# A change to a kernel

A Trainium2 kernel in raw Bass. Each change is traced through the code before it is run; then its result is given, and at the end why.

## The inputs

From the reference program:

~~~python
kernel_name = 'mk_adaln_attn_ffn_d1_seqx_r8_ce6c6a'
~~~

The reference program's inputs, by name, type and shape:

~~~text
x: float32 [32, 32, 512]
itok_B_0_15: int32 [32]
itok_B_78_3631: int32 [32]
L0_cond_weights: float32 [16, 32, 32]
L0_attn_Wq: float32 [512, 4096]
L0_attn_bq: float32 [4096]
L0_attn_Wk: float32 [512, 4096]
L0_attn_bk: float32 [4096]
L0_attn_Wv: float32 [512, 4096]
L0_attn_bv: float32 [4096]
L0_attn_Wo: float32 [4096, 512]
L0_attn_bo: float32 [512]
L0_attn_gq: float32 [4096]
L0_attn_gk: float32 [4096]
L0_cond2_log_dt: float32 [32]
L0_cond2_C: float32 [32, 64, 2]
L0_cond2_log_A_real: float32 [32, 64]
L0_cond2_A_imag: float32 [32, 64]
L0_cond2_D: float32 [32]
L0_ffn_gate: float32 [8, 16]
L0_ffn_kernel: float32 [512, 512]
L0_ffn_bias: float32 [512]
L0_ffn_lora_A: float32 [16, 32, 512]
L0_ffn_lora_B: float32 [16, 512, 32]
L0_ffn_lora_A_shared: float32 [32, 512]
L0_ffn_lora_B_shared: float32 [512, 32]
~~~

## The kernel

This version passes the check below. Parts that the changes do not touch are left out, as marked.

~~~python
import itertools
from contextlib import ExitStack
import concourse.bass as bass
from concourse import mybir
F32 = mybir.dt.float32
F32R = mybir.dt.float32r
I32 = mybir.dt.int32
ALU = mybir.AluOpType
ACT = mybir.ActivationFunctionType
AX_X = mybir.AxisListType.X
P = 128
BATCH, SEQ, FEAT = 32, 32, 512
TOK = BATCH * SEQ
HEADS, HD = 32, 128
# ... lines 15 to 21 stand in the diff
QUAD = 4
NQ = HEADS // QUAD
OCT = 8
PAIR_BANK = (2, 4, 0, 6)
PV_BANK = (2, 3, 0, 1)
# ... lines 27 to 29 left out
NCOND, NLORA, RANK = 16, 16, 32
NSTATE = 64
CL, CA = 32, FEAT // 32
# ... lines 33 to 38 left out
MAGIC = 12582912.0
PI_F32 = 3.1415925
LN2_HI, LN2_LO = 0.693359375, -2.12194440e-4
# ... lines 42 to 47 stand in the diff
                  lora_as, lora_bs, kpad, v_scr, a_scr, b_scr, bs_scr, out):
    ctx = ExitStack()
    with ctx:
        def sb(name, shape, dt=F32, scope=ctx):
            return scope.enter_context(nc.sbuf_tensor(name, shape, dt))
        def sem(name):
            return ctx.enter_context(nc.semaphore(name))
        def overlay(*lots):
            made = []
            for n, lot in enumerate(lots):
# ... lines 58 to 63 left out
        def bank(n, width=512):
            return psum[:, n * 512:n * 512 + width]
        ident = sb("ident", [P, P])
        ones = sb("ones", [P, P])
        params = sb("params", [P, 9, 32])
# ... lines 69 to 81 left out
        PARAM = dict(bq=0, bk=1, gq=2, gk=3, bv=4, log_a=5, a_im=6, c_re=7, c_im=8)
# ... lines 83 to 87 left out
        (toep1,), (at_hi0, at_lo0), (mix_hi, mix_lo) = overlay(
            [("toep1", [P, 16, 512], F32)],
            [("at_hi0", [P, OCT, HALF], F32R), ("at_lo0", [P, OCT, HALF], F32R)],
            [("mix_hi", [P, KC, TOK], F32R), ("mix_lo", [P, KC, TOK], F32R)])
# ... lines 92 to 165 left out
        w_raw, w_hi, w_lo = (w_raw0, w_raw1), (w_hi0, w_hi1), (w_lo0, w_lo1)
        small = sb("small", [P, 16, 32])
        SM = {n: i for i, n in enumerate("log_dt dt ea xr th den rden thx ex t0 t1 er ei nr ni t2".split())}
        SM["cr2"], SM["ci2"] = SM["xr"], SM["th"]
        def sm(name, lo=0, hi=P):
            return small[lo:hi, SM[name], :]
        x_in = [sem(f"x_in{n}") for n in range(4)]
        cond_in, prm_in, c_in, misc_in = sem("cond_in"), sem("prm_in"), sem("c_in"), sem("misc_in")
# ... lines 174 to 180 stand in the diff
        mix_mm, mixhi_ok, mixlo_ok, mixf_ok = (sem(n) for n in ("mix_mm", "mixhi_ok", "mixlo_ok", "mixf_ok"))
        t_ok, t3_ok, thi_ok, tlo_ok = sem("t_ok"), sem("t3_ok"), sem("thi_ok"), sem("tlo_ok")
        gqk_ok = sem("gqk_ok")
        w_in = [sem("w_in0"), sem("w_in1")]
        ws_start, ws_ok, whi_ok, wlo_ok = (sem(n) for n in ("ws_start", "ws_ok", "whi_ok", "wlo_ok"))
        p1_mm, p2_mm, p3_mm, p4_mm, p5_mm, p6_mm, p7_mm = (sem(f"p{n}_mm") for n in range(1, 8))
        p1_ok, c11_ok, u2_ok, u3_ok, u4_ok, c12_ok, c22_ok, c21_ok = (
            sem(n) for n in ("p1_ok", "c11_ok", "u2_ok", "u3_ok", "u4_ok", "c12_ok", "c22_ok", "c21_ok"))
# ... lines 189 to 236 left out
        block = ctx.enter_context(nc.Block())
        @block.sync
        def _(sp):
            def load_x(n):
                sp.dma_start(x_nat[:, 2 * n:2 * n + 2, :], x_rows[:, 2 * n:2 * n + 2, :]).then_inc(x_in[n], 16)
            sp.dma_start(cond_nat[:], cond_w.rearrange("n c d -> n (c d)")).then_inc(cond_in, 16)
            load_x(0)
            load_x(2)
            def load_qk(h, slot):
# ... lines 246 to 254 stand in the diff
            for q in range(4):
                sp.dma_start(las_nat[quadrant(q)], lora_as.rearrange("r (c q f) -> q r c f", q=4, f=32)[q]).then_inc(las_in, 16)
            for h in range(2, 6):
                sp.wait_ge(wlo_ok, h - 1)
                load_qk(h, h % 2)
            sp.wait_ge(lora_tr, 2)
            for c in range(KC):
# ... lines 262 to 266 left out
            with sp.Fori(3, HEADS // 2) as i:
                for j in range(2):
                    sp.wait_ge(wlo_ok, i * 2 + (j - 1))
                    load_qk(i * 2 + j, j)
            def load_v(t, block):
                cols = (2 * t + block // 2) * 512
                k = slice(2 * (block % 2), 2 * (block % 2) + 2)
                sp.dma_start(wv_raw[:, block], wv_cols[:, k, cols:cols + 512]).then_inc(wv_in[block], 16)
            def spill(t, part, done, groups=slice(0, HG)):
                sp.dma_start(v_scr[t, :, part, 512 * groups.start:512 * groups.stop],
                             v_sb[:, part, groups, :].rearrange("p g n -> p (g n)")).then_inc(done, 16)
            def load_o(m, part):
                quad = 2 * GROUP_ORDER[m] + part
                tile = (wo_raw_a, wo_raw_b)[part]
                sp.dma_start(tile[:], wo_rows[:, quad * QUAD:quad * QUAD + QUAD, :]).then_inc(wo_in[part], 16)
# ... lines 282 to 286 left out
            sp.wait_ge(tlo_ok, 4)
            for block in range(4):
                load_v(0, block)
            for t in range(3):
# ... lines 291 to 308 left out
                for pair in range(2):
                    sp.wait_ge(vc21_ok, 2 * t + pair + 1)
# ... lines 311 to 374 left out
        @block.gpsimd
        def _(pool):
# ... lines 377 to 379 left out
            gp.iota(cond_no[:], [[0, 1]], base=0, channel_multiplier=1,
# ... lines 381 to 384 left out
            gp.affine_select(out=ident[:], in_=ident[:], compare_op=ALU.not_equal, fill=1.0, base=0,
                             pattern=[[-1, P]], channel_multiplier=1).then_inc(const_ok, 1)
            def combine(h, slot, count, early=False):
# ... lines 388 to 394 stand in the diff
                pool.wait_ge(w_in[slot], count)
                gp.tensor_tensor(part("s1"), part("k1"), part("k2"), ALU.add).then_inc(done, 1)
                gp.tensor_tensor(part("s3"), part("q1"), part("k1"), ALU.subtract).then_inc(done, 1)
                pool.wait_ge(done, base + 2)
                gp.tensor_tensor(part("s2"), part("s1"), part("q1"), ALU.subtract).then_inc(done, 1)
                pool.wait_ge(done, base + 3)
                gp.tensor_tensor(part("s4"), part("q2"), part("s2"), ALU.subtract).then_inc(done, 1)
# ... lines 402 to 408 stand in the diff
                gp.tensor_tensor(b12, b22, b12, ALU.subtract).then_inc(t_ok, 1)
                pool.wait_ge(t_ok, 4 * n + 2)
# ... lines 411 to 423 stand in the diff
            def step(ins):
                count[0] += 1
                ins.then_inc(ssm, 1)
                pool.wait_ge(ssm, count[0])
            pool.wait_ge(prm_ok, 1)
# ... lines 429 to 435 stand in the diff
            def exp_reduce(x, k, poly):
                step(gp.tensor_scalar(x, x, 88.0, -87.0, ALU.min, ALU.max))
# ... lines 438 to 440 left out
                for part in (LN2_HI, LN2_LO):
                    step(gp.tensor_scalar(poly, k, -part, None, ALU.mult))
# ... lines 443 to 451 left out
            combine(2, 0, 64)
# ... lines 453 to 471 left out
            combine(8, 0, 160)
            step(gp.tensor_copy(sm("ex"), sm("xr")))
            exp_reduce(sm("ex"), sm("t0"), sm("t1"))
            combine(9, 1, 160)
            exp_series(sm("ex"), sm("t0"), sm("t1"))
            combine(10, 0, 192)
            combine(11, 1, 192)
            with pool.Fori(6, HEADS // 2) as i:
                for j in range(2):
                    combine(i * 2 + j, j, i * 32 + 32)
            def first_sums():
# ... lines 483 to 486 left out
                gp.tensor_tensor(s1, k1, k2, ALU.add).then_inc(vs_ok, 1)
                pool.wait_ge(vs_ok, 1)
# ... lines 489 to 495 stand in the diff
                pool.wait_ge(wvlo_ok, 2)
                gp.tensor_tensor(q2, q2, s2, ALU.subtract).then_inc(vs_ok, 1)
            def value_sums(t):
# ... lines 499 to 502 left out
                gp.tensor_tensor(q1, q1, k1, ALU.subtract).then_inc(vs_ok, 1)
# ... lines 504 to 507 left out
                gp.tensor_tensor(s2, k2, q1, ALU.subtract).then_inc(vs_ok, 1)
                pool.wait_ge(vs_ok, 4 * t + 3)
                pool.wait_ge(wvlo_ok, 7 * t + 2)
                gp.tensor_tensor(q2, q2, s2, ALU.subtract).then_inc(vs_ok, 1)
# ... lines 512 to 594 left out
            def mix_lora(which):
                terms = [0]
                for n in range(NLORA):
# ... lines 598 to 612 left out
                    if n > 0 or which == 1:
                        pool.wait_ge(lora, (2 * NLORA - 1) * which + 2 * n - (n > 0))
                    gp.tensor_tensor(term, weights, gates, ALU.mult).then_inc(lora, 1)
                    if n > 0:
                        pool.wait_ge(lora, (2 * NLORA - 1) * which + 2 * n)
# ... lines 618 to 625 left out
            pool.wait_ge(la_in, 16 * KC)
# ... lines 627 to 629 left out
            pool.wait_ge(lb_in, 16 * KC)
# ... lines 631 to 643 left out
        @block.tensor
        def _(pe):
            mm = nc.tensor.matmul
            def product3(out, terms, close=True):
                last = None
                for n, (lh, ll, rh, rl) in enumerate(terms):
                    mm(out, lh, rh, start=(n == 0), stop=False)
                    mm(out, lh, rl, start=False, stop=False)
                    last = mm(out, ll, rh, start=False, stop=(close and n == len(terms) - 1))
                return last
            def spin(n, tile, to):
                for _ in range(n):
                    mm(bank(to, P), tile, tile, start=True, stop=True)
            pe.wait_ge(zero_ok, 1)
            spin(3, mix_w[:, 0, :], 7)
# ... lines 659 to 669 stand in the diff
                    pe.wait_ge(mixlo_ok, n - 5)
                    if n == 6:
                        pe.wait_ge(mixf_ok, 1)
                for c in range(KC):
                    last = mm(bank(2 + n % 6)[:, P * c:P * c + P], x_nat[:, g, P * c:P * c + P],
                              mix_w[:, g, :], start=True, stop=True)
                last.then_inc(mix_mm, 1)
# ... lines 677 to 679 left out
            for n in range(9):
                last = nc.tensor.transpose(bank(1)[:, 32 * n:32 * n + 32], prm_nat[:, n, :], ident[0:32, 0:32])
            last.then_inc(prm_mm, 1)
            TOK1, TOK2 = slice(0, HALF), slice(HALF, TOK)
            K1, K2 = (0, 1), (2, 3)
            def product(n, block, slot, hi, lo, chunks, tok):
                last = None
                for i, c in enumerate(chunks):
                    wh = w_hi[slot][:, W[block], HD * i:HD * i + HD]
                    wl = w_lo[slot][:, W[block], HD * i:HD * i + HD]
                    mm(bank(n), wh, hi[:, c, tok], start=(i == 0), stop=False)
                    mm(bank(n), wh, lo[:, c, tok], start=False, stop=False)
                    last = mm(bank(n), wl, hi[:, c, tok], start=False, stop=(i == 1))
                return last
            def p1(slot):
                product(0, "q1", slot, mix_hi, mix_lo, K1, TOK1).then_inc(p1_mm, 1)
            def p2(slot):
                product(5, "q2", slot, mix_hi, mix_lo, K2, TOK1).then_inc(p2_mm, 1)
            def p3(slot):
                product(3, "s4", slot, mix_hi, mix_lo, K2, TOK2).then_inc(p3_mm, 1)
            def p4(slot):
                product(1, "k2", slot, t_hi, t_lo, K2, TOK1).then_inc(p4_mm, 1)
            def p5(slot):
                product(2, "s1", slot, t_hi, t_lo, K1, TOK1).then_inc(p5_mm, 1)
            def p6(slot):
                product(1, "s2", slot, t_hi, t_lo, K2, TOK2).then_inc(p6_mm, 1)
            def p7(slot):
# ... lines 707 to 713 stand in the diff
                    for b in range(BPG):
                        tok = slice(P * g + SEQ * b, P * g + SEQ * b + SEQ)
                        last = mm(bank(6)[quadrant(b), SEQ * g:SEQ * g + SEQ], qk_sb[:, slot, 0, tok],
                                  qk_sb[:, slot, 1, tok], start=True, stop=True, tile_position=(0, 32 * b))
                last.then_inc(s_mm, 1)
            def head_qk(h, slot):
                second = isinstance(h, int) and h == 1
                if second:
                    pe.wait_ge(wlo1_ok, 1)
                else:
                    pe.wait_ge(wlo_ok, h + 1)
                pe.wait_ge(p1_ok, h)
                p1(slot)
# ... lines 727 to 761 stand in the diff
                    head_qk(i * 2 + j, j)
            VALUE = ((mix_hi, mix_lo, K1, 0), (mix_hi, mix_lo, K2, 0), (t_hi, t_lo, K2, 1), (t_hi, t_lo, K1, 0),
                     (mix_hi, mix_lo, K2, 1), (t_hi, t_lo, K1, 1), (t_hi, t_lo, K2, 0))
            def value_pair(t, j, pair):
                hi, lo, chunks, half = VALUE[j]
                slot = (7 * t + j) % 4
                b = PAIR_BANK[(14 * t + 2 * j + pair) % 4]
                for n in range(2):
                    g = HG * half + 2 * pair + n
                    last = product3(bank(b + n), [(hi[:, c, P * g:P * g + P], lo[:, c, P * g:P * g + P],
                                                   ring_hi[slot][:, i, :], ring_lo[slot][:, i, :])
                                                  for i, c in enumerate(chunks)])
                last.then_inc(vp_mm, 1)
            def value(t):
                for j in range(7):
                    pe.wait_ge(wvlo_ok, 7 * t + j + 1)
# ... lines 778 to 792 stand in the diff
                        elif j == 0:
                            pe.wait_ge(vc22_ok, old)
# ... lines 795 to 807 left out
                        value_pair(t, j, pair)
# ... lines 809 to 811 left out
            def norm_sums():
                pe.wait_ge(k_sum, HEADS - 1)
                for b in range(BPG):
                    last = mm(bank(7, G * SEQ)[quadrant(b), :], ones[:, quadrant(b)],
                              sumsq[:, 1, :].rearrange("p (g b k) -> p b g k", g=G, b=BPG)[:, b], start=True, stop=True,
                              tile_position=(0, 32 * b))
                last.then_inc(vk_mm, 1)
                pe.wait_ge(q_sum, HEADS - 1)
                for g in range(G):
                    for b in range(BPG):
                        last = mm(bank(7)[quadrant(b), G * SEQ + g:G * SEQ + g + 1],
                                  sumsq[:, 0, P * g + SEQ * b:P * g + SEQ * b + SEQ],
                                  ones[:, 0:1], start=True, stop=True, tile_position=(0, 32 * b))
                last.then_inc(vq_mm, 1)
            for t in range(4):
                value(t)
            def attend(n):
# ... lines 829 to 838 left out
                for u in range(OCT):
                    part = (1 if u < QUAD else 0) + (2 if n == 0 else 0)
# ... lines 841 to 847 left out
                    for g in range(HG):
                        last = mm(bank(PV_BANK[u % 4])[:, P * g:P * g + P], v_sb[:, part, g, cols], p_blocks[:, u, g, :],
                                  start=True, stop=True)
                    last.then_inc(pv_mm, 1)
            def project_first(n):
# ... lines 853 to 855 left out
                for g in range(HG):
# ... lines 857 to 860 left out
                    tok = slice(P * g, P * g + P)
                    for h in range(QUAD):
                        mm(bank(4 + g), at_hi[:, h, tok], wo_hi_a[:, h, :], start=(h == 0), stop=False)
                        mm(bank(4 + g), at_hi[:, h, tok], wo_lo_a[:, h, :], start=False, stop=False)
                        last = mm(bank(4 + g), at_lo[:, h, tok], wo_hi_a[:, h, :], start=False, stop=False)
                last.then_inc(wo_half, 1)
            def project_second(n, g):
# ... lines 868 to 870 left out
                tok = slice(P * g, P * g + P)
                for h in range(QUAD):
                    mm(bank(4 + g), at_hi[:, QUAD + h, tok], wo_hi_b[:, h, :], start=False, stop=False)
                    mm(bank(4 + g), at_hi[:, QUAD + h, tok], wo_lo_b[:, h, :], start=False, stop=False)
                    last = mm(bank(4 + g), at_lo[:, QUAD + h, tok], wo_hi_b[:, h, :], start=False, stop=(h == QUAD - 1))
                last.then_inc(wo_mm, 1)
            for n in range(7):
                if n == 1:
                    pe.wait_ge(tab_ok, 1)
                    pe.wait_ge(alo_ok, OCT * n)
                    for h in range(SEQ):
                        i, q = h // 4, h % 4
                        last = mm(bank(0)[32 * q:32 * q + CA, CL * i:CL * i + CL], u_tab[:, :, 8 * q + i],
# ... lines 884 to 889 left out
            def transpose_x2(g):
# ... lines 891 to 893 left out
                for c in range(KC):
                    last = nc.tensor.transpose(bank(g % 4)[:, P * c:P * c + P], acc[:, g, P * c:P * c + P], ident[:, :])
# ... lines 896 to 909 left out
            def convolve(u):
# ... lines 911 to 917 left out
                for c in range(KC):
                    for q in range(BPG):
                        ch = 4 * u + q
                        last = mm(bank(2 + u % 2)[quadrant(q), P * c:FEAT], x2p[:, ch, c, :],
# ... lines 922 to 924 left out
            def turn(u):
# ... lines 926 to 929 left out
                for c in range(KC):
                    last = nc.tensor.transpose(bank(4 + u % 2)[:, P * c:P * c + P], y_tok[:, u % 2, P * c:P * c + P],
# ... lines 932 to 942 left out
            for j in range(G // 2):
                for c in range(KC):
                    for k in range(2):
                        g = 2 * j + k
                        last = mm(bank(0)[2 * RANK * k:2 * RANK * k + 2 * RANK, P * j:P * j + P], a_all[:, c, g, :],
                                  y_t[:, c, BPG * g:BPG * g + BPG, :], start=(c == 0), stop=(c == KC - 1),
                                  tile_position=(0, 64 * k))
            last.then_inc(ax_mm, 1)
# ... lines 951 to 954 left out
            for g in range(G):
# ... lines 956 to 967 left out
                mm(o, ax_lo[:, g, :], b_hi[:, g // 2, :], start=False, stop=True).then_inc(out_mm, 1)
        @block.scalar
        def _(act):
            sc = nc.scalar
# ... lines 972 to 979 left out
            sc.activation(probe[:], probe[:], ACT.Copy).then_inc(probe_done, 1)
            act.dma_start(prm_nat[:, 9, :], ssm_c.rearrange("h n two -> h (n two)")).then_inc(c_in, 16)
            for n, v in enumerate((bq, bk, gq, gk, bv)):
                act.dma_start(prm_nat[:, n, :], v.rearrange("(h d) -> h d", d=HD)).then_inc(prm_in, 16)
# ... lines 984 to 992 left out
            def split_hi(slot, lo, hi):
                return sc.activation(w_hi[slot][:, lo:hi, :].rearrange("p b n -> p (b n)"),
                                     w_raw[slot][:, lo + 1:hi + 1, :].rearrange("p b n -> p (b n)"), ACT.Copy)
            def mix_out(n):
                tok = slice(P * MIX_ORDER[n], P * MIX_ORDER[n] + P)
                act.wait_ge(mix_mm, n + 1)
                src = bank(2 + n % 6).rearrange("p (c t) -> p c t", c=KC)
                if n in MIXF_ACT:
# ... lines 1001 to 1011 stand in the diff
            sc.activation(params[:].rearrange("p n h -> p (n h)"), bank(1, 288), ACT.Copy).then_inc(prm_ok, 1)
            act.wait_ge(w_in[1], 32)
            split_hi(1, 0, 3).then_inc(whi1_ok, 1)
            def bias(name, h):
                return params[:, PARAM[name], bass.ds(here(h), 1)]
            def halves(n):
                return slice(HALF * n, HALF * n + HALF)
            def t_hi_out(n):
                chunks, tok = ((slice(0, 2), 0), (slice(0, 2), 1), (slice(2, 4), 1), (slice(2, 4), 0))[n]
                act.wait_ge(t_ok, 9 + n)
                act.wait_ge(t3_ok, n + 1)
                sc.activation(t_hi[:, chunks, halves(tok)], mix_f[:, chunks, halves(tok)], ACT.Copy).then_inc(thi_ok, 1)
            def extract(h):
# ... lines 1025 to 1046 stand in the diff
                if 2 <= j < 6:
                    order = (0, 0, 3, 1, 4, 2) if t == 0 else (0, 0, 3, 2, 4, 1)
                    act.wait_ge(vs_ok, 4 * t + order[j])
# ... lines 1050 to 1060 stand in the diff
            def head(h, slot, last_head=False):
                first = isinstance(h, int) and h == 0
                if not (isinstance(h, int) and h < 2):
                    extract(h - 2)
# ... lines 1065 to 1072 stand in the diff
                    split_value(0)
# ... lines 1074 to 1079 stand in the diff
                    sc.activation(sumsq[:, 0, :], qk_sb[:, slot, 0, :], ACT.Square).then_inc(q_sq, 1)
                else:
                    if not (isinstance(h, int) and h < 2):
                        act.wait_ge(q_sum, h - 1)
                    sc.activation(sq[:, 0, :], qk_sb[:, slot, 0, :], ACT.Square).then_inc(q_sq, 1)
                act.wait_ge(q_sq, h + 1)
                if first:
                    act.wait_ge(gqk_ok, 2)
                at = here(h)
                sc.activation(qk_sb[:, slot, 0, :], qk_sb[:, slot, 0, :], ACT.Copy,
# ... lines 1090 to 1092 left out
            with act.Fori(1, HEADS // 2 - 1) as i:
                for j in range(2):
                    head(i * 2 + j, j)
            head(HEADS - 2, 0)
# ... lines 1097 to 1103 stand in the diff
                b = PAIR_BANK[(14 * t + pair) % 4]
                sc.activation(v_sb[:, V_K1, 2 * pair:2 * pair + 2, :].rearrange("p g n -> p (g n)"), bank(b, 1024),
                              ACT.Copy).then_inc(v1_ok, 1)
            def exp_scores(n):
                act.wait_ge(soft, n * 6 + 3)
                sc.activation(sm_s[:], sm_s[:], ACT.Exp).then_inc(e_ok, 1)
            def attn_out(n):
                at_hi = attn(n)[0]
                for u in range(OCT):
                    act.wait_ge(pv_mm, OCT * n + u + 1)
                    h = OCT * UNITS[n][0] + u
                    sc.activation(at_hi[:, u, :], bank(PV_BANK[u % 4]), ACT.Identity,
                                  bias=params[:, PARAM["bv"], h:h + 1]).then_inc(ahi_ok, 1)
            def split_o(m, part):
                hi, raw = ((wo_hi_a, wo_raw_a), (wo_hi_b, wo_raw_b))[part]
                act.wait_ge(wo_in[part], m * 16 + 16)
                if m == 0:
                    act.wait_ge(vp_mm, 2 * (26 + 2 * part))
                sc.activation(hi[:].rearrange("p h n -> p (h n)"), raw[:].rearrange("p h n -> p (h n)"),
                              ACT.Copy).then_inc(wohi_ok, 1)
            def tables():
                act.wait_ge(ang_ok, 1)
                sc.activation(sm("thx"), sm("xr"), ACT.Tanh, scale=0.5).then_inc(fn_ok, 1)
                sc.activation(ang[:], ang[:], ACT.Sin).then_inc(fn_ok, 1)
# ... lines 1128 to 1135 stand in the diff
            act.wait_ge(norm, 1)
            sc.activation(var_k[:], inv_norm[:], ACT.Sqrt).then_inc(std_ok, 1)
            act.wait_ge(probe_done, 2)
            sc.activation(probe[:], probe[:], ACT.Exp).then_inc(probe_done, 1)
            for i in range(1, 28):
                t, j = i // 7, i % 7
                if j == 0:
                    split_value(i + 2)
# ... lines 1144 to 1151 stand in the diff
                    tables()
            split_o(0, 0)
            for n in range(8):
                if n == 1:
                    act.wait_ge(kern_mm, 1)
                    act.wait_ge(acc_set, G)
                    for q in range(4):
                        rows = slice(32 * q, 32 * q + CA)
                        last = sc.activation(k_sb[rows].rearrange("a h c -> a (h c)"), bank(0, 8 * CL)[rows, :], ACT.Copy)
                    last.then_inc(kern_ok, 1)
# ... lines 1162 to 1170 left out
            def x2_out(g):
                act.wait_ge(xt_mm, g + 1)
                sc.activation(x2p[:, :, :, BPG * g:BPG * g + BPG].rearrange("p s c b -> p c b s"),
                              bank(g % 4).rearrange("p (c b s) -> p c b s", c=KC, b=BPG), ACT.Copy).then_inc(x2p_ok, 1)
# ... lines 1175 to 1177 left out
            sc.activation(ffn_hi[:].rearrange("p c n -> p (c n)"), ffn_raw[:].rearrange("p c n -> p (c n)"),
                          ACT.Copy).then_inc(fhi_ok, 1)
            for u in range(8):
                act.wait_ge(turn_mm, u + 1)
                part = slice(4 * u, 4 * u + 4)
                turned = bank(4 + u % 2).rearrange("p (c s b) -> p c b s", c=KC, s=4)
                if u < 7:
                    sc.activation(y_hi[:, :, :, part], turned, ACT.Copy).then_inc(yhi_ok, 1)
                    sc.activation(y_t[:, :, :, part], turned, ACT.Copy).then_inc(yt_ok, 1)
                else:
                    sc.activation(y_t[:, :, :, part], turned, ACT.Copy).then_inc(yt_ok, 1)
                    sc.activation(y_hi[:, :, :, part], turned, ACT.Copy).then_inc(yhi_ok, 1)
                if u == 3:
                    act.wait_ge(b_in, 64)
                    sc.activation(b_hi[:].rearrange("p j n -> p (j n)"), b_all[:].rearrange("p j n -> p (j n)"),
                                  ACT.Copy).then_inc(bhi_ok, 1)
# ... lines 1194 to 1199 left out
            for k in range(2):
                sc.activation(half_groups(ax_hi, k), low_rank(k), ACT.Copy).then_inc(axhi_ok, 1)
        @block.vector
        def _(dve):
            v = nc.vector
            v.memset(mix_w[:], 0.0).then_inc(zero_ok, 1)
# ... lines 1206 to 1213 left out
            v.tensor_scalar(onehot[:], cond_f[:], cond_no[:, 0:1], None, ALU.is_equal).then_inc(hot_ok, 1)
            def split_lo(h, slot):
                dve.wait_ge(whi_ok, h)
# ... lines 1217 to 1231 stand in the diff
                dve.wait_ge(mixhi_ok, n + 1)
                v.tensor_tensor(mix_lo[:, :, tok], src, mix_hi[:, :, tok].bitcast(F32), ALU.subtract).then_inc(mixlo_ok, 1)
                if n not in MIXF_ACT:
                    v.tensor_copy(mix_f[:, :, tok], src).then_inc(mixf_ok, 1)
# ... lines 1236 to 1238 left out
                                  for chunks in (slice(0, 2), slice(2, 4)) for i in range(2))
            dve.wait_ge(mixf_ok, 4)
# ... lines 1241 to 1248 stand in the diff
            v.tensor_tensor(b21, b21, b22, ALU.subtract).then_inc(t3_ok, 1)
            def halves(n):
                return slice(HALF * n, HALF * n + HALF)
            CH1, CH2 = slice(0, 2), slice(2, 4)
            def t_low(n):
                chunks, tok = ((CH1, 0), (CH1, 1), (CH2, 1), (CH2, 0))[n]
                dve.wait_ge(thi_ok, n + 1)
                v.tensor_tensor(t_lo[:, chunks, halves(tok)], mix_f[:, chunks, halves(tok)],
                                t_hi[:, chunks, halves(tok)].bitcast(F32), ALU.subtract).then_inc(tlo_ok, 1)
            def post(n, h, slot):
                q1, q2 = (qk_sb[:, slot, 0, halves(i)] for i in range(2))
                k1, k2 = (qk_sb[:, slot, 1, halves(i)] for i in range(2))
                if n == "c11":
                    dve.wait_ge(p1_ok, h + 1)
                    dve.wait_ge(p2_mm, h + 1)
# ... lines 1264 to 1277 stand in the diff
                    dve.wait_ge(c12_ok, h + 1)
# ... lines 1279 to 1289 stand in the diff
                if not (isinstance(h, int) and h == 1):
                    dve.wait_ge(total, h - 1)
                v.tensor_tensor(sumsq[:, m, :], sumsq[:, m, :], sq[:, m, :], ALU.add).then_inc(total, 1)
            def split_value(jj):
                t, j = jj // 7, jj % 7
                dve.wait_ge(wvhi_ok, jj + 1)
                if j == 2:
                    dve.wait_ge(vs_ok, 4 * t + 4)
# ... lines 1298 to 1311 stand in the diff
                post("c12", h, slot)
                if last_head:
                    split_value(0)
                    split_value(1)
                post("c22", h, slot)
# ... lines 1317 to 1332 stand in the diff
            dve.wait_ge(lbs_in, 16)
            v.transpose(lbs_t[:], lbs_nat[:]).then_inc(lora_tr, 1)
            with dve.Fori(1, HEADS // 2 - 1) as i:
                for j in range(2):
                    head(i * 2 + j, j)
            head(HEADS - 2, 0)
            head(HEADS - 1, 1, last_head=True)
            post("c21", HEADS - 1, 1)
            add_squares(0, HEADS - 1, q_sq, q_sum)
            add_squares(1, HEADS - 1, k_sq, k_sum)
            def value_post(t, j, pair):
                def part(n):
                    return v_sb[:, n, 2 * pair:2 * pair + 2, :].rearrange("p g n -> p (g n)")
                q1, q2, k1, k2 = part(V_Q1), part(V_Q2), part(V_K1), part(V_K2)
                src = bank(PAIR_BANK[(14 * t + 2 * j + pair) % 4], 1024)
                now = 2 * t + pair + 1
                dve.wait_ge(vp_mm, 14 * t + 2 * j + pair + 1)
# ... lines 1350 to 1417 left out
            def spread(n):
# ... lines 1419 to 1423 left out
                for b in range(BPG):
                    last = v.transpose(p_blocks[quadrant(b), :, :, quadrant(b)].rearrange("p h g q -> p (h g) q"),
# ... lines 1426 to 1499 left out
            def y_low(u):
                dve.wait_ge(yhi_ok, u + 1)
                dve.wait_ge(yt_ok, u + 1)
                part = slice(4 * u, 4 * u + 4)
# ... lines 1504 to 1560 left out
~~~

## The check

Each version is built for the chip and then run in the instruction-level simulator with its race detector on. The run must end, and the outputs must be finite and agree with the reference within bounds. A version can fail by a data race, a semaphore race, a deadlock, NaN or inf, wrong values, a read of memory that it has not written, or a refusal by the build. The simulator fills memory that was never written with NaN and refuses most reads of bytes that still belong to an earlier tile.

## Change 1, to the kernel above

~~~diff
--- before.py
+++ after.py
@@ -15,7 +15,7 @@
 INNER = HEADS * HD
 KC = FEAT // P
 G = TOK // P
-MIX_ORDER = (0, 4, 1, 5, 2, 6, 3, 7)
+MIX_ORDER = (0, 4, 1, 5, 2, 3, 6, 7)
 BPG = P // SEQ
 MIXF_ACT = (1, 3, 5, 7)
 HALF = TOK // 2
@@ -42,6 +42,7 @@
 EXP_COEFFS = [1 / 5040, 1 / 720, 1 / 120, 1 / 24, 1 / 6, 1 / 2, 1.0, 1.0]
 RAW = ("k1", "k2", "q1", "q2", "s1", "s2", "s3", "s4")
 W = {n: i - 1 for i, n in enumerate(RAW)}
+FIRST = {n: i for i, n in enumerate(RAW[:4])}
 KIB = 256
 def build_program(nc, x, cond_idx, lengths, cond_w, wq, bq, wk, bk, wv, bv, wo, bo, gq, gk,
                   log_dt, ssm_c, log_a, a_im, ssm_d, gate, ffn_w, ffn_b, lora_a, lora_b,
@@ -174,7 +175,7 @@
         c_dup = sem("c_dup")
         const_ok, sel_const = sem("const_ok"), sem("sel_const")
         condf_ok, hot_ok, whi0_ok = sem("condf_ok"), sem("hot_ok"), sem("whi0_ok")
-        wlo0_ok, whi1_ok, wlo1_ok = sem("wlo0_ok"), sem("whi1_ok"), sem("wlo1_ok")
+        whi1_ok, wlo1_ok = sem("whi1_ok"), sem("wlo1_ok")
         zero_ok = sem("zero_ok")
         prm_mm, prm_ok = sem("prm_mm"), sem("prm_ok")
         mixw_mm, mixw_ok = sem("mixw_mm"), sem("mixw_ok")
@@ -246,9 +247,9 @@
                 for m in range(2):
                     sp.dma_start(w_raw[slot][:, 2 - 2 * m:4 - 2 * m, :].rearrange("p b (c n) -> p (b c) n", n=HD),
                                  wqk_cols[m][:, :, bass.ds(h * HD, HD)]).then_inc(w_in[slot], 16)
-            load_qk(0, 0)
             load_x(1)
             load_x(3)
+            load_qk(0, 0)
             load_qk(1, 1)
             sp.dma_start(gate_b[:].rearrange("p b n -> p (b n)"), every_partition(gate, G * NLORA)).then_inc(gate_in, 16)
             sp.dma_start(lbs_nat[:], lora_bs.rearrange("(c p) r -> p c r", p=P)).then_inc(lbs_in, 16)
@@ -388,7 +389,7 @@
                 def part(name):
                     return w_raw[slot][:, W[name] + 1, :]
                 if early:
-                    done, base = ws_start, h * 4
+                    done, base = ws_start, h * 4 - 4
                 else:
                     done, base = ws_ok, h * 4 - 8
                     pool.wait_ge(wlo_ok, h - 1)
@@ -402,7 +403,7 @@
             def token_sums(n):
                 b11, b12, b21, b22 = (mix_f[:, chunks, HALF * i + P * n:HALF * i + P * n + P]
                                       for chunks in (slice(0, 2), slice(2, 4)) for i in range(2))
-                pool.wait_ge(mixf_ok, n + 1)
+                pool.wait_ge(mixf_ok, (1, 2, 4)[n])
                 pool.wait_ge(mixhi_ok, 2 * n + 2)
                 gp.tensor_tensor(b11, b12, b11, ALU.subtract).then_inc(t_ok, 1)
                 pool.wait_ge(t_ok, 4 * n + 1)
@@ -411,13 +412,13 @@
                 gp.tensor_tensor(b22, b22, b11, ALU.subtract).then_inc(t_ok, 1)
                 pool.wait_ge(t_ok, 4 * n + 3)
                 gp.tensor_tensor(b21, b21, b22, ALU.subtract).then_inc(t_ok, 1)
-            combine(0, 0, 32, early=True)
             pool.wait_ge(c_in, 16)
             for part in range(2):
                 src = prm_nat[:, 9, :].rearrange("h (n two) -> h n two", two=2)[:, :, part]
                 gp.tensor_copy(prm_nat[:, 7 + part, :].rearrange("h (d n) -> h d n", d=2),
                                repeat(src, 1, 2)).then_inc(c_dup, 1)
             gp.memset(ones[:], 1.0).then_inc(const_ok, 1)
+            combine(1, 1, 32, early=True)
             for n in range(3):
                 token_sums(n)
             count = [0]
@@ -429,7 +430,6 @@
             gp.tensor_tensor(dqk[:], param("bq"), param("bk"), ALU.subtract).then_inc(gqk_ok, 1)
             step(gp.tensor_tensor(gqk[:], param("gq"), param("gk"), ALU.mult))
             gp.tensor_scalar(gqk[:], gqk[:], 2.0, None, ALU.mult).then_inc(gqk_ok, 1)
-            combine(1, 1, 32, early=True)
             pool.wait_ge(misc_in, 96)
             step(gp.tensor_copy(len_col[:], len_row_i[:]))
             gp.memset(kzero[:], 0.0).then_inc(kzero_ok, 1)
@@ -489,7 +489,7 @@
                 pool.wait_ge(wv_in[R_Q1], 16)
                 gp.tensor_tensor(k1, q1, k1, ALU.subtract).then_inc(vs_ok, 1)
                 pool.wait_ge(vs_ok, 2)
-                pool.wait_ge(p4_mm, HEADS - 1)
+                pool.wait_ge(p4_mm, HEADS - 2)
                 pool.wait_ge(wlo_ok, HEADS)
                 gp.tensor_tensor(s2, k2, k1, ALU.subtract).then_inc(vs_ok, 1)
                 pool.wait_ge(vs_ok, 3)
@@ -659,11 +659,11 @@
             pe.wait_ge(cond_in, 32)
             pe.wait_ge(hot_ok, 1)
             for n in range(2):
-                last = mm(bank(n), onehot[:].rearrange("n q b -> n (q b)"), cond_nat[:, 512 * n:512 * n + 512],
-                          start=True, stop=True)
-            last.then_inc(mixw_mm, 1)
-            spin(6, onehot[:].rearrange("n q b -> n (q b)"), 7)
-            pe.wait_ge(mixw_ok, 1)
+                mm(bank(n), onehot[:].rearrange("n q b -> n (q b)"),
+                   cond_nat[:].rearrange("n (c d) -> n c d", d=32)[:, :, 16 * n:16 * n + 16],
+                   start=True, stop=True).then_inc(mixw_mm, 1)
+            spin(2, onehot[:].rearrange("n q b -> n (q b)"), 7)
+            pe.wait_ge(mixw_ok, 2)
             for n, g in enumerate(MIX_ORDER):
                 pe.wait_ge(x_in[g // 2], 16)
                 if n >= 6:
@@ -707,7 +707,11 @@
                 product(4, "s3", slot, t_hi, t_lo, K1, TOK2).then_inc(p7_mm, 1)
             def head_scores(h, slot):
                 pe.wait_ge(q_ok, h + 1)
-                pe.wait_ge(c21_ok, h + 1)
+                if isinstance(h, int) and h == 0:
+                    pe.wait_ge(p1_ok, 1)
+                    pe.wait_ge(c22_ok, 1)
+                else:
+                    pe.wait_ge(c21_ok, h)
                 if not (isinstance(h, int) and h < 1):
                     pe.wait_ge(s_ok, h)
                 for g in range(G):
@@ -727,35 +731,45 @@
                 pe.wait_ge(c11_ok, h)
                 p2(slot)
                 if second:
+                    pe.wait_ge(prm_ok, 1)
                     pe.wait_ge(wlo_ok, 2)
-                pe.wait_ge(c21_ok, h)
+                    pe.wait_ge(tlo_ok, 3)
+                else:
+                    pe.wait_ge(c21_ok, h - 1)
                 p6(slot)
-                pe.wait_ge(u4_ok, h)
+                if not second:
+                    pe.wait_ge(u4_ok, h - 1)
                 p5(slot)
                 pe.wait_ge(c12_ok, h)
                 p3(slot)
-                pe.wait_ge(u3_ok, h)
+                if second:
+                    pe.wait_ge(c22_ok, 1)
+                else:
+                    pe.wait_ge(u3_ok, h - 1)
                 p7(slot)
                 head_scores(h - 1, 1 - slot)
-                pe.wait_ge(u2_ok, h + 1)
+                if second:
+                    pe.wait_ge(tlo_ok, 4)
+                pe.wait_ge(u2_ok, h)
                 p4(slot)
-            pe.wait_ge(prm_ok, 1)
-            pe.wait_ge(wlo0_ok, 1)
-            pe.wait_ge(mixlo_ok, 7)
-            p1(0)
-            p2(0)
+            def first_head(n, which, tok):
+                last = None
+                for c in range(KC):
+                    block = FIRST[which + ("1" if c < 2 else "2")]
+                    wh = w_hi[0][:, block, HD * (c % 2):HD * (c % 2) + HD]
+                    wl = w_lo[0][:, block, HD * (c % 2):HD * (c % 2) + HD]
+                    mm(bank(n), wh, mix_hi[:, c, tok], start=(c == 0), stop=False)
+                    mm(bank(n), wh, mix_lo[:, c, tok], start=False, stop=False)
+                    last = mm(bank(n), wl, mix_hi[:, c, tok], start=False, stop=(c == KC - 1))
+                return last
+            pe.wait_ge(wlo_ok, 1)
+            pe.wait_ge(mixlo_ok, 6)
+            first_head(0, "k", TOK1).then_inc(p1_mm, 1)
+            first_head(5, "q", TOK1).then_inc(p2_mm, 1)
             pe.wait_ge(mixlo_ok, 8)
-            pe.wait_ge(wlo_ok, 1)
-            p3(0)
-            pe.wait_ge(tlo_ok, 1)
-            p5(0)
-            pe.wait_ge(tlo_ok, 2)
-            p7(0)
-            pe.wait_ge(tlo_ok, 3)
-            p6(0)
-            pe.wait_ge(tlo_ok, 4)
-            pe.wait_ge(u2_ok, 1)
-            p4(0)
+            first_head(3, "q", TOK2).then_inc(p3_mm, 1)
+            pe.wait_ge(mixf_ok, 2)
+            first_head(4, "k", TOK2).then_inc(p7_mm, 1)
             head_qk(1, 1)
             with pe.Fori(1, HEADS // 2) as i:
                 for j in range(2):
@@ -778,15 +792,15 @@
                     for pair in range(2):
                         now, old = 2 * t + pair + 1, 2 * t + pair - 1
                         if j == 0 and t == 0 and pair == 0:
-                            pe.wait_ge(u4_ok, HEADS)
+                            pe.wait_ge(u4_ok, HEADS - 1)
                             pe.wait_ge(c12_ok, HEADS)
                         elif j == 0 and t == 0:
                             pe.wait_ge(c11_ok, HEADS)
                             pe.wait_ge(c22_ok, HEADS)
-                            pe.wait_ge(u3_ok, HEADS)
+                            pe.wait_ge(u3_ok, HEADS - 1)
                         elif j == 1 and t == 0 and pair == 0:
                             pe.wait_ge(p1_ok, HEADS)
-                            pe.wait_ge(c21_ok, HEADS)
+                            pe.wait_ge(c21_ok, HEADS - 1)
                         elif j == 1 and t == 0:
                             pe.wait_ge(s_ok, HEADS)
                             pe.wait_ge(var_ok, 2)
@@ -1001,11 +1015,10 @@
                     sc.activation(mix_f[:, :, tok], src, ACT.Copy)
                 sc.activation(mix_hi[:, :, tok], src, ACT.Copy).then_inc(mixhi_ok, 1)
             act.wait_ge(w_in[0], 32)
-            split_hi(0, 0, 3).then_inc(whi0_ok, 1)
+            sc.activation(w_hi[0][:, 0:4, :].rearrange("p b n -> p (b n)"),
+                          w_raw[0][:, 0:4, :].rearrange("p b n -> p (b n)"), ACT.Copy).then_inc(whi0_ok, 1)
             for n in range(4):
                 mix_out(n)
-            act.wait_ge(ws_start, 4)
-            split_hi(0, 3, 7).then_inc(whi0_ok, 1)
             for n in range(4, G):
                 mix_out(n)
             act.wait_ge(prm_mm, 1)
@@ -1025,22 +1038,30 @@
                 act.wait_ge(s_mm, h + 1)
                 dst = scores[:].rearrange("p h g k -> p (h g k)")[:, bass.ds(here(h) * (G * 32), G * 32)]
                 sc.activation(dst, bank(6, G * 32), ACT.Copy).then_inc(s_ok, 1)
+            def first_out(which, tok, n, product_done, vector, done):
+                act.wait_ge(product_done, 1)
+                sc.activation(qk_sb[:, 0, which, halves(tok)], bank(n), ACT.Identity, bias=bias(vector, 0)).then_inc(done, 1)
             def square_k(h, slot):
-                act.wait_ge(c21_ok, h + 1)
                 if isinstance(h, int) and h == 0:
+                    act.wait_ge(p1_ok, 1)
+                    act.wait_ge(c22_ok, 1)
                     out = sumsq[:, 1, :]
                 else:
+                    act.wait_ge(c21_ok, h)
                     out = sq[:, 1, :]
                     if not (isinstance(h, int) and h == 1):
                         act.wait_ge(k_sum, h - 1)
                 sc.activation(out, qk_sb[:, slot, 1, :], ACT.Square).then_inc(k_sq, 1)
             def split_next(h, slot):
                 if isinstance(h, int) and h == 0:
-                    act.wait_ge(ws_start, 8)
+                    act.wait_ge(ws_start, 4)
                     split_hi(1, 3, 7).then_inc(whi_ok, 1)
                 else:
                     act.wait_ge(ws_ok, h * 4)
-                    act.wait_ge(p4_mm, h)
+                    if isinstance(h, int) and h == 1:
+                        act.wait_ge(p7_mm, 1)
+                    else:
+                        act.wait_ge(p4_mm, h - 1)
                     split_hi(1 - slot, 0, 7).then_inc(whi_ok, 1)
             def split_value(jj):
                 t, j = jj // 7, jj % 7
@@ -1050,11 +1071,11 @@
                 else:
                     act.wait_ge(wv_in[R_Q1 if j == 0 else R_Q2 if j == 1 else R_K2], 16 * t + 16)
                 if jj < 3:
-                    act.wait_ge(p4_mm, HEADS - 1)
+                    act.wait_ge(p4_mm, HEADS - 2)
                     if jj == 2:
                         act.wait_ge(wlo_ok, HEADS)
                 elif jj == 3:
-                    act.wait_ge(p4_mm, HEADS)
+                    act.wait_ge(p4_mm, HEADS - 1)
                 else:
                     act.wait_ge(vp_mm, 2 * (jj - 3))
                 sc.activation(flat2(ring_hi[jj % 4][:]), value_raw(j, t), ACT.Copy).then_inc(wvhi_ok, 1)
@@ -1065,8 +1086,11 @@
                 act.wait_ge(p1_mm, h + 1)
                 sc.activation(qk_sb[:, slot, 1, halves(0)], bank(0), ACT.Identity, bias=bias("bk", h)).then_inc(p1_ok, 1)
                 if first:
-                    for n in range(4):
-                        t_hi_out(n)
+                    t_hi_out(0)
+                    t_hi_out(1)
+                    first_out(0, 0, 5, p2_mm, "bq", c11_ok)
+                    t_hi_out(2)
+                    t_hi_out(3)
                 else:
                     square_k(h - 1, 1 - slot)
                 if last_head:
@@ -1074,6 +1098,9 @@
                     split_value(1)
                 else:
                     split_next(h, slot)
+                if first:
+                    first_out(0, 1, 3, p3_mm, "bq", c12_ok)
+                    first_out(1, 1, 4, p7_mm, "bk", c22_ok)
                 act.wait_ge(c11_ok, h + 1)
                 act.wait_ge(c12_ok, h + 1)
                 if first:
@@ -1097,7 +1124,7 @@
             head(HEADS - 1, 1, last_head=True)
             extract(HEADS - 2)
             square_k(HEADS - 1, 1)
-            def first_out(t, pair):
+            def value_first(t, pair):
                 act.wait_ge(vp_mm, 14 * t + pair + 1)
                 if t > 0:
                     act.wait_ge(vk1_out[pair], 16 * t)
@@ -1128,8 +1155,8 @@
                 sc.activation(expo[:], expo[:], ACT.Exp).then_inc(fn_ok, 1)
             split_value(2)
             split_value(3)
-            first_out(0, 0)
-            first_out(0, 1)
+            value_first(0, 0)
+            value_first(0, 1)
             extract(HEADS - 1)
             act.wait_ge(probe_done, 1)
             sc.activation(probe[:], probe[:], ACT.Sqrt).then_inc(probe_done, 1)
@@ -1144,8 +1171,8 @@
                 if i + 3 < 28 and j != 6:
                     split_value(i + 3)
                 if j == 0:
-                    first_out(t, 0)
-                    first_out(t, 1)
+                    value_first(t, 0)
+                    value_first(t, 1)
                 if i == 12:
                     exp_scores(0)
                 if i == 24:
@@ -1217,15 +1244,18 @@
                 v.tensor_tensor(w_lo[slot][:].rearrange("p b n -> p (b n)"),
                                 w_raw[slot][:, 1:8, :].rearrange("p b n -> p (b n)"),
                                 w_hi[slot][:].rearrange("p b n -> p (b n)").bitcast(F32), ALU.subtract).then_inc(wlo_ok, 1)
-            dve.wait_ge(mixw_mm, 1)
-            v.transpose(mix_w[:].rearrange("p g (b d) -> p d (g b)", d=32),
-                        bank(0, 1024).rearrange("p (c d) -> p d c", d=32)).then_inc(mixw_ok, 1)
-            def first_lo(a, b, slot=0):
+            for n in range(2):
+                dve.wait_ge(mixw_mm, n + 1)
+                v.transpose(mix_w[:].rearrange("p g (b d) -> p d (g b)", d=32)[:, 16 * n:16 * n + 16, :],
+                            bank(n).rearrange("p (c d) -> p d c", d=16)).then_inc(mixw_ok, 1)
+            def second_lo(a, b, slot=1):
                 return v.tensor_tensor(w_lo[slot][:, a:b, :].rearrange("p b n -> p (b n)"),
                                        w_raw[slot][:, a + 1:b + 1, :].rearrange("p b n -> p (b n)"),
                                        w_hi[slot][:, a:b, :].rearrange("p b n -> p (b n)").bitcast(F32), ALU.subtract)
             dve.wait_ge(whi0_ok, 1)
-            first_lo(0, 3).then_inc(wlo0_ok, 1)
+            v.tensor_tensor(w_lo[0][:, 0:4, :].rearrange("p b n -> p (b n)"),
+                            w_raw[0][:, 0:4, :].rearrange("p b n -> p (b n)"),
+                            w_hi[0][:, 0:4, :].rearrange("p b n -> p (b n)").bitcast(F32), ALU.subtract).then_inc(wlo_ok, 1)
             def mix_out(n):
                 tok = slice(P * MIX_ORDER[n], P * MIX_ORDER[n] + P)
                 src = bank(2 + n % 6).rearrange("p (c t) -> p c t", c=KC)
@@ -1241,8 +1271,6 @@
             v.tensor_tensor(b11, b12, b11, ALU.subtract).then_inc(t3_ok, 1)
             dve.wait_ge(t3_ok, 1)
             v.tensor_tensor(b12, b22, b12, ALU.subtract).then_inc(t3_ok, 1)
-            dve.wait_ge(whi0_ok, 2)
-            first_lo(3, 7).then_inc(wlo_ok, 1)
             dve.wait_ge(t3_ok, 2)
             v.tensor_tensor(b22, b22, b11, ALU.subtract).then_inc(t3_ok, 1)
             dve.wait_ge(t3_ok, 3)
@@ -1264,14 +1292,14 @@
                     v.scalar_tensor_tensor(q1, bank(5), dqk[:, bass.ds(h, 1)], k1, ALU.add, ALU.add).then_inc(c11_ok, 1)
                 elif n == "u2":
                     dve.wait_ge(c11_ok, h + 1)
-                    dve.wait_ge(p6_mm, h + 1)
+                    dve.wait_ge(p6_mm, h)
                     v.tensor_tensor(k1, bank(1), k1, ALU.add).then_inc(u2_ok, 1)
                 elif n == "u4":
-                    dve.wait_ge(u2_ok, h + 1)
-                    dve.wait_ge(p5_mm, h + 1)
+                    dve.wait_ge(u2_ok, h)
+                    dve.wait_ge(p5_mm, h)
                     v.tensor_tensor(k2, bank(2), k1, ALU.add).then_inc(u4_ok, 1)
                 elif n == "c12":
-                    dve.wait_ge(u4_ok, h + 1)
+                    dve.wait_ge(u4_ok, h)
                     dve.wait_ge(p3_mm, h + 1)
                     v.scalar_tensor_tensor(q2, bank(3), dqk[:, bass.ds(h, 1)], k2, ALU.add, ALU.add).then_inc(c12_ok, 1)
                 elif n == "c22":
@@ -1279,11 +1307,11 @@
                     dve.wait_ge(p7_mm, h + 1)
                     v.tensor_tensor(k2, bank(4), k2, ALU.add).then_inc(c22_ok, 1)
                 elif n == "u3":
-                    dve.wait_ge(u4_ok, h + 1)
+                    dve.wait_ge(u4_ok, h)
                     v.tensor_tensor(k1, bank(4), k1, ALU.add).then_inc(u3_ok, 1)
                 else:
-                    dve.wait_ge(u3_ok, h + 1)
-                    dve.wait_ge(p4_mm, h + 1)
+                    dve.wait_ge(u3_ok, h)
+                    dve.wait_ge(p4_mm, h)
                     v.tensor_tensor(k1, bank(1), k1, ALU.add).then_inc(c21_ok, 1)
             def add_squares(m, h, done, total):
                 dve.wait_ge(done, h + 1)
@@ -1298,14 +1326,17 @@
                 v.tensor_tensor(flat2(ring_lo[jj % 4][:]), value_raw(j, t), flat2(ring_hi[jj % 4][:]).bitcast(F32),
                                 ALU.subtract).then_inc(wvlo_ok, 1)
             def head(h, slot, last_head=False):
-                post("c21", h - 1, 1 - slot)
                 if not (isinstance(h, int) and h == 1):
+                    post("c21", h - 1, 1 - slot)
                     add_squares(0, h - 1, q_sq, q_sum)
                 post("c11", h, slot)
                 post("u2", h, slot)
                 post("u4", h, slot)
                 if not last_head:
-                    dve.wait_ge(p4_mm, h)
+                    if isinstance(h, int) and h == 1:
+                        dve.wait_ge(p7_mm, 1)
+                    else:
+                        dve.wait_ge(p4_mm, h - 1)
                     split_lo(h + 1, 1 - slot)
                 if not (isinstance(h, int) and h == 1):
                     add_squares(1, h - 1, k_sq, k_sum)
@@ -1317,16 +1348,12 @@
                 post("u3", h, slot)
             for n in range(3):
                 t_low(n)
+            dve.wait_ge(whi1_ok, 1)
+            second_lo(0, 3).then_inc(wlo1_ok, 1)
+            t_low(3)
+            dve.wait_ge(whi_ok, 1)
+            second_lo(3, 7).then_inc(wlo_ok, 1)
             dve.wait_ge(gqk_ok, 1)
-            post("c11", 0, 0)
-            t_low(3)
-            post("u2", 0, 0)
-            dve.wait_ge(whi1_ok, 1)
-            first_lo(0, 3, 1).then_inc(wlo1_ok, 1)
-            for part in ("u4", "c12", "c22", "u3"):
-                post(part, 0, 0)
-            dve.wait_ge(whi_ok, 1)
-            first_lo(3, 7, 1).then_inc(wlo_ok, 1)
             head(1, 1)
             dve.wait_ge(las_in, 16 * 4)
             v.transpose(las_t[:], las_nat[:]).then_inc(lora_tr, 1)
~~~

### Trace

1. Hunks in order.
- `MIX_ORDER`: groups 3 and 6 swap at n=5,6.
- `FIRST`: k1, k2, q1, q2 become 0..3.
- `wlo0_ok` removed; `load_qk(0, 0)` follows the x loads.
- `combine` early base becomes `h * 4 - 4`; only head 1 is early, and it moves before `token_sums`, whose mixf counts become (1, 2, 4).
- PE conditioning: two matmuls over a strided `cond_nat`, `mixw_mm` counted per bank; DVE does two transposes, `mixw_ok` to 2.
- PE head 0: direct products into banks 0, 5, 3, 4 replace the seven products. The `prm_ok` wait moves to `head_qk(1)`.
- p4/p5/p6 and u2/u3/u4/c21 counts fall by one.
- ACT: one split of w_hi[0] blocks 0:4; `first_out` evacuates banks 5, 3, 4; `value_first` is a rename.
- DVE: `second_lo`, and the posts of head 0 go.

2. Conditioning. The operand `[:, :, 16 * n:16 * n + 16]` is 32 x 16 = 512 columns, one bank. Viewed with d=16, `bank(n)` gives 16 blocks of 32 columns, and the output slice `[:, 16 * n:16 * n + 16, :]` is also 16 x 32. The DVE may read bank 0 while PE writes bank 1, which are different banks. `pe.wait_ge(mixw_ok, 2)` covers both halves of `mix_w`. This closes.

3. Mix order. n=0..7 gives groups 0,4,1,5,2,3,6,7. Does `token_sums(2)` see groups 2 and 6? Both are even n (4 and 6), so DVE writes their `mix_f`, with `mixf_ok` 3 and 4; the wait is for 4. Sums 0 and 1 use g0/g4 (mixf 1, mixhi 2) and g1/g5 (mixf 2, mixhi 4). The DVE's own sum takes groups 3 and 7 (n=5 and 7, ACT), after its waits up to `mixhi_ok` 8. `mixlo_ok` 6 covers groups 0..3, which are TOK1. These close.

4. Banks of the first head. Bank 0 is free after `mixw_ok` 2. Bank 5 held n=3, covered by `mixlo_ok` 6. Bank 3 held n=1 and n=7, covered by `mixlo_ok` 8. Bank 4 held n=2, whose `mix_f` copy is covered by `mixf_ok` 2. Bank 1 holds the parameters; its first new product is p6 of head 1, behind `pe.wait_ge(prm_ok, 1)`. No bank conflict.

5. Values of head 0. `first_head` runs c=0..3 with block 1 for c<2, else block 2, over the full contraction. Banks 0, 5, 3, 4 become K TOK1, Q TOK1, Q TOK2, K TOK2, with biases bk, bq, bq, bk. These are the four halves the old c21, c11, c12 and c22 left. `load_qk` fills raw blocks 0:4, and the split reads just those. Correct.

6. Counts. Head h now has p4, p5, p6, u2, u3, u4 and c21 count h. Head 1: PE waits `tlo_ok` 3 before p6, p5, p7 and `tlo_ok` 4 before p4; p4 waits `u2_ok` 1, which is head 1's own u2. Head 2: `c21_ok` 1, `u4_ok` 1, `u3_ok` 1. A middle head 16: 15 for each, so head 15 is finished. End: `value` waits `u4_ok`, `u3_ok`, `c21_ok` for 31, the final count. `p4_mm` 30 is head 30 done. All match.

7. Mixed incrementers. `c11_ok` goes up by ACT for head 0 and by DVE for head 1. DVE's second needs `p2_mm` 2, and PE issues that product after `c11_ok` 1. For c12, `p3_mm` 2 follows `c12_ok` 1; for c22, `p7_mm` 2 follows `c22_ok` 1. No semaphore race.

8. Deadlock. Pool's `combine(1)` needs only `w_in[1]` 32, loaded without a wait. ACT waits t_ok 9..12 from Pool and DVE, then p2, p3 and p7 of head 0, which PE issues without ACT's scores. DVE does `second_lo(3,7)` after `whi_ok` 1, set by `split_next(0)` behind `ws_start` 4. `combine(2)` needs `wlo_ok` 1, set early. No cycle.

9. The moved `prm_ok` wait. Writer: `sc.activation(params[:]...).then_inc(prm_ok, 1)` on ACT. First reader: ACT's own `sc.activation(qk_sb[:, slot, 1, halves(0)], bank(0), ACT.Identity, bias=bias("bk", h))` in head 0. What orders them? Before, PE waited `prm_ok` 1 ahead of `p1(0)`, and ACT's `act.wait_ge(p1_mm, h + 1)` carried that back. Now PE waits `wlo_ok` 1 and `mixlo_ok` 6 ahead of `first_head(0, "k", TOK1)`. `wlo_ok` 1 rests on `whi0_ok`, and `mixlo_ok` 6 on `mixhi_ok` 6; ACT increments both before the params copy.

10. Is there another route? Between copy and reader ACT waits `w_in[1]` 32 (a DMA) and `p1_mm` 1. PE did raise `prm_mm` before the copy, which says nothing of its end. Pool waits `prm_ok`, but ACT first depends on that at `gqk_ok` 2, later than the bias read. `whi1_ok` is raised after the copy, yet only DVE consumes it, after `t_low(2)`, which itself needs `thi_ok` 3 from ACT after the reader. The printed ACT lines hold no wait on `prm_ok`, and the three omitted lines 1090 to 1092 come after the reader's definition.

11. Does queue order suffice? The Trainium skill, on the Vector engine page, says that a same-engine read after write is not made safe by the drain, and reports a ScalarE result used as the next operation's scale read stale. It also says one intervening DVE operation removed the effect; here `split_hi(1, 0, 3)` stands between. That lowers the hardware risk, but supplies no semaphore edge. The kernel treats such pairs as needing waits: `act.wait_ge(q_sq, h + 1)` guards ACT's own overwrite, and `square_k(0)` now waits `p1_ok` and `c22_ok`, both raised by ACT. By that pattern the bias read is an unordered access.

12. Remaining places. ACT's split of w_hi[0] for head 2 waits `p7_mm` 1, the last read by head 0. `square_k(0)` has its waits. The reuse of w_raw[0] follows `wlo_ok` 1. All close.

13. Weighing: arithmetic, counts, banks and progress hold. The one fault is the ACT write of `params` followed by its bias read with no semaphore path, once `prm_ok` left the chain before the first product. A race detector would meet it at head 0's first evacuation. The doubt is whether it counts ACT's own order as sufficient. The forecast is a data race on `params`.

Verdict before the run: it fails with a data race (chance of passing: 33 in 100).

### Result

The version failed with a data race.

~~~text
RaceCondition: Single-core race (core 0)
READ(params) without proper synchronization with prior op WRITE(params) which is Activation instruction #32, but this READ is only synchronized with Activation instructions through #28.
Prior Instruction I-4014 : ACT Activation wait:S[prm_mm]>=1 out=[dt.float32@params_set:[[288, 128], [1, 288]]] in=[dt.float32@psum_set+512:[[4096, 128], [1, 288]], 0, 1, 0] func=ActivationFunctionType.Copy  update:S[prm_ok]++1
Current Instruction I-4018 : ACT Activation wait:S[p1_mm]>=1 out=[dt.float32@qk_sb_set+1024:[[4096, 128], [1, 512]]] in=[dt.float32@psum_set:[[4096, 128], [1, 512]], dt.float32@params_set+32:[[288, 128], [1, 1]], 1, 0] func=ActivationFunctionType.Identity  update:S[p1_ok]++1
~~~

## Trying a fix

Steps 9 and 10 found this. Instruction #32, I-4014, is the `params` copy raising `prm_ok`; I-4018 is head 0's `bk` bias read behind `p1_mm`, synchronized only through #28. ACT needs its own `prm_ok` wait; placed before `bias`, it also covers all three `first_out` reads.

~~~diff
--- before.py
+++ after.py
@@ -1026,4 +1026,5 @@
             act.wait_ge(w_in[1], 32)
             split_hi(1, 0, 3).then_inc(whi1_ok, 1)
+            act.wait_ge(prm_ok, 1)
             def bias(name, h):
                 return params[:, PARAM[name], bass.ds(here(h), 1)]
~~~

The wait stands after the writer and ahead of every `bias` read in ACT's stream, so `p1_ok` and the three `first_out` evacuations are all covered. `prm_ok` is raised once, by an earlier ACT instruction, so the wait cannot deadlock and no count moves. PE keeps its own wait before bank 1 is reused. The remaining risk is a later fault that this race hid, likely in the shifted counts or in lines left out; the counts recounted from printed lines hold. Chance of passing: 85 in 100.

The patched version passed the check.

The run confirms that the missing `prm_ok` wait was the only fault the check met; the patched version was not run on a chip. The patch cures the race with a real completion wait and keeps the whole change. ACT can no longer start head 0's evacuation before the copy of `params` has ended, an order that the data requires. A wait under `if first:` just before that bias read would serve as well.

## Why change 1 failed

The rule comes from the message: an ACT read of `params` must be properly synchronized with the prior ACT write. ACT's own queue order does not count for such a pair. Before the change, PE's `pe.wait_ge(prm_ok, 1)` ahead of `p1(0)` carried the copy's completion back to ACT through `p1_mm`.

Harm on a chip is unclear (not run). The Trainium skill's Vector engine page reports a ScalarE accumulator output read stale by the very next operation as its `scale`, and staleness removed by one intervening Vector operation. Here `split_hi(1, 0, 3)` and two waits, on `w_in[1]` and `p1_mm`, stand between.

The trace in hindsight. The forecast was right. Steps 9 and 10 decided it. One slip is in step 8, "ACT waits t_ok 9..12 from Pool and DVE": in the printed code Pool alone raises `t_ok` (four per `token_sums`, 12 in all), while DVE raises `t3_ok`, which ACT awaits at 1 to 4. The same sentence puts p2 after all of `t_ok` 9..12; in the code ACT awaits `p2_mm` 1 between `t_hi_out(1)` and `t_hi_out(2)`, so before `t_ok` 11 and 12. The finding rests on neither. The result settles step 13's doubt: the checker does not take ACT's own order as sufficient.

To carry over. When a wait is moved later on one engine, list every engine that inherited its ordering through a later semaphore. That includes the engine that raised it: here ACT's own bias read depended on PE's wait for `prm_ok`.
